# A change to a kernel

A Trainium2 kernel in raw Bass for eight cores. Each change is traced through the code before it is run; then its result is given, and at the end why.

## The inputs

From the reference program:

~~~python
kernel_name = 'mk_seq_postln_d1_jaxref_1024_54949a'
def setup_inputs(seed: int = 0):
    np.random.seed(seed)
    _w = jnp.asarray
    def _L0_attn_setup():
        import jax, jax.numpy as jnp
        import numpy as np
        DT = 1.0
        N_HEAD = 16
        key = jax.random.key(seed)
        ks = jax.random.split(key, 10)
        B, T, D = (2, 2048, 1024)
        s = 1.0 / np.sqrt(D)
        return {'x': jax.random.normal(ks[0], (B, T, D), dtype=jnp.float32), 'Wq': jax.random.uniform(ks[1], (D, D), jnp.float32, -s, s), 'bq': jnp.zeros((D,), jnp.float32), 'Wk': jax.random.uniform(ks[2], (D, D), jnp.float32, -s, s), 'bk': jnp.zeros((D,), jnp.float32), 'Wv': jax.random.uniform(ks[3], (D, D), jnp.float32, -s, s), 'bv': jnp.zeros((D,), jnp.float32), 'Wo': jax.random.uniform(ks[4], (D, D), jnp.float32, -s, s), 'bo': jnp.zeros((D,), jnp.float32), 'alpha': jnp.float32(0.01)}
    _L0_attn_in = _L0_attn_setup()
    def _L0_ffn_setup():
        import jax, jax.numpy as jnp
        import numpy as np
        BLOCK = 16
        _GRID = jnp.array([0.0, 0.5, 1.0, 1.5, 2.0, 3.0, 4.0, 6.0], dtype=jnp.float32)
        _MID = jnp.array([0.25, 0.75, 1.25, 1.75, 2.5, 3.5, 5.0], dtype=jnp.float32)
        def fp4_quant_dequant(x):
            shape = x.shape
            xb = x.reshape(shape[:-1] + (shape[-1] // BLOCK, BLOCK))
            scale = jnp.max(jnp.abs(xb), axis=-1, keepdims=True) / 6.0
            scale = jnp.maximum(scale, jnp.float32(1e-12))
            xn = xb / scale
            idx = jnp.searchsorted(_MID, jnp.abs(xn))
            q = _GRID[idx] * jnp.sign(xn) * scale
            return q.reshape(shape)
        def fp4_linear(x, w):
            xq = fp4_quant_dequant(x)
            wq = fp4_quant_dequant(w)
            return jnp.einsum('bsk,nk->bsn', xq, wq)
        key = jax.random.key(seed)
        k1, k2, k3, k4 = jax.random.split(key, 4)
        H, I = (1024, 2816)
        x = jax.random.normal(k1, (4, 4096, H), dtype=jnp.float32)
        w_gate = jax.random.normal(k2, (I, H), dtype=jnp.float32) * 0.02
        w_up = jax.random.normal(k3, (I, H), dtype=jnp.float32) * 0.02
        w_down = jax.random.normal(k4, (H, I), dtype=jnp.float32) * 0.02
        return {'x': x, 'w_gate': w_gate, 'w_up': w_up, 'w_down': w_down}
    _L0_ffn_in = _L0_ffn_setup()
    _d = {
        "L0_attn_x": _L0_attn_in["x"],
        "L0_attn_Wq": _L0_attn_in["Wq"],
        "L0_attn_bq": _L0_attn_in["bq"],
        "L0_attn_Wk": _L0_attn_in["Wk"],
        "L0_attn_bk": _L0_attn_in["bk"],
        "L0_attn_Wv": _L0_attn_in["Wv"],
        "L0_attn_bv": _L0_attn_in["bv"],
        "L0_attn_Wo": _L0_attn_in["Wo"],
        "L0_attn_bo": _L0_attn_in["bo"],
        "L0_attn_alpha": _L0_attn_in["alpha"],
        "L0_ffn_w_gate": _L0_ffn_in["w_gate"],
        "L0_ffn_w_up": _L0_ffn_in["w_up"],
        "L0_ffn_w_down": _L0_ffn_in["w_down"],
    }
    _x0 = _d["L0_attn_x"]
    _d["L0_attn_x"] = jax.random.normal(jax.random.fold_in(jax.random.key(seed), 1), (8, 2048, 1024), dtype=_x0.dtype)
    del _x0
    return _d
~~~

## The kernel

This version passes the check below. Parts that the changes do not touch are left out, as marked.

~~~python
import numpy as np
import concourse.bass as bass
import concourse.mybir as mybir
from concourse.bass_utils import run_bass_kernel_spmd
from contextlib import ExitStack
F32 = mybir.dt.float32
BF16 = mybir.dt.bfloat16
U16 = mybir.dt.uint16
AF = mybir.ActivationFunctionType
ALU = mybir.AluOpType
AX = mybir.AxisListType
T = 2048
D = 1024
NP = 8
NTT = T // 128
NCT = D // 128
QC = 512
NQC = T // QC
I_FF = 2816
HF = I_FF // 2
NIT = I_FF // 128
EPS = 1e-5
S_MUL = 2.0 ** 63 / 6.0
S_MIN = 1e-12 * 2.0 ** 63
X_MUL = (1.0 - 2.0 ** -24) * 2.0 ** -63
Q_MUL = 2.0 ** 63
UNITS = [(hp, qc) for hp in range(NP) for qc in range(NQC)]
NU = len(UNITS)
def unit_steps(qc):
    di = [4 * qc + i for i in range(4)]
    nd = [("N", k) for k in range(NTT) if k not in di]
    return (nd[0:3] + [("F", di[0], di[1])] + nd[3:6] + [("D", di[0], di[1])]
            + nd[6:9] + [("F", di[2], di[3])] + nd[9:12] + [("D", di[2], di[3])])
STEPS = [unit_steps(qc) for _, qc in UNITS]
S_RANK = [j - (j > 7) for j in range(16)]
FIRST_JOBS = []
# ... lines 37 to 41 left out
FIRST_BANK = (4, 5, 0, 1, 2, 3)
# ... lines 43 to 59 left out
JOBS = unit_jobs()
JOB_STEP = [[4 * (i * 4 // len(js)) for i in range(len(js))] for js in JOBS]
PASS_STEP = (0, 0, 0, 1, 1, 1, 2, 2)
ALL_JOBS = FIRST_JOBS + [job for js in JOBS for job in js]
PROJ_NO = {job: i + 1 for i, job in enumerate(ALL_JOBS)}
KV_NO = {job: i + 1 for i, job in enumerate(j for j in ALL_JOBS if j[0] != "Q")}
Q_NO = {job[1:]: i + 1 for i, job in enumerate(j for j in ALL_JOBS if j[0] == "Q")}
PB, DB = 4, 5
NPROJ = len(ALL_JOBS)
def bank_before(job):
    i = PROJ_NO[job] - 1
    if i < 6:
        return None
    if i < len(FIRST_JOBS):
        return ALL_JOBS[i - 6]
    return ALL_JOBS[12] if i == len(FIRST_JOBS) else ALL_JOBS[i - 1]
def v_no(g, kt):
    return KV_NO[("V", g, kt - kt % 2)]
CHUNKS = [(("g", "u")[i], n, 0) for n in range(NIT) for i in range(2)]
CHUNKS += [("d", n, h) for n in range(8) for h in range(2)]
NCH = len(CHUNKS)
Q_COST = (1.22, 0.25, 0.56, 1.23, 0.69, 0.43, 1.23)
def chunk_cols(k):
    return HF if CHUNKS[k][0] == "d" else D
def quant_cost(n, F):
    return Q_COST[n] * (1 if n == 1 else F / 1024.0) + 0.11
def step_cost(u, j):
    c = 0.75 * (j % 4 == 1)
    if j == 0 and u > 0:
        c += 0.75 * (2 if u > 24 else 1)
    if j == 6 and u > 1:
        c += 1.5
    for i, job in enumerate(JOBS[u]):
        if job[0] == "Q":
            c += 0.8 * (3 if 0 < job[2] < 3 else 2) * (j == JOB_STEP[u][i] + 4)
        else:
            c += 0.8 * (j == JOB_STEP[u][i] + 2)
    return c
def quant_plan():
    per, ends, k, n, have = [], [], 0, 0, 0.0
    for g in range(16 * NU):
        have += STEP_US - step_cost(g // 16, g % 16)
        count = 0
        while k < NCH and have > 0.5 * quant_cost(n, chunk_cols(k)):
            have -= quant_cost(n, chunk_cols(k))
            count += 1
            n += 1
            if n == 7:
                ends.append(g)
                k, n = k + 1, 0
        per.append(count)
    assert k == NCH, (k, n)
    return per, ends
STEP_US = 1.43
QUANT_OPS, QUANT_END = quant_plan()
SEG = [(0, 4), (4, 4), (8, 3), (11, 4), (15, 4), (19, 3)]
def chunk_after(u, j):
    return min([k for k in range(NCH) if QUANT_END[k] >= 16 * u + j] or [NCH - 1])
GATE_LOADS = {}
for _c, _at in ((1, (24, 5)), (2, (25, 5)), (3, (26, 5)), (4, (28, 9))):
    GATE_LOADS.setdefault(chunk_after(*_at), []).append(_c)
W_SLOT = [5, 6, 7, 8] + [k % 6 for k in range(NTT - 4)]
W_TURN = [W_SLOT[:t + 1].count(W_SLOT[t]) for t in range(NTT)]
W_ALL = [W_SLOT.count(s) for s in range(9)]
RING = [("X", 1), ("X", 2), ("X", 3)]
for _t in range(NTT):
# ... lines 126 to 128 left out
RING_NO = {use: i for i, use in enumerate(RING)}
RING_LOADS = {use: sum(i % 3 == n % 3 for i in range(3, n + 1)) for n, use in enumerate(RING)}
def ring_stores(n):
    return sum(i % 3 == n % 3 and RING[i][0] == "D" for i in range(n + 1))
FQ = [("X", 0), ("X", 1), ("X", 2), ("X", 3)]
for _t in range(NTT):
# ... lines 135 to 137 left out
FQ_AT = {c: 7 * i for i, c in enumerate(FQ)}
class Once:
    def __init__(self, e):
        self.e = e
        self.made = {}
    def wait_ge(self, sem, n):
        if n > self.made.get(sem, 0):
            self.e.wait_ge(sem, n)
            self.made[sem] = n
class Pump:
    def __init__(self):
        self.waiting = []
        self.count = {}
    def add(self, name, steps):
        self.waiting.append((name, steps))
        self.count[name] = 0
    def one(self):
        name, steps = self.waiting[0]
        cost = next(steps)
        self.count[name] += 1
        if self.count[name] == 7:
            self.waiting.pop(0)
        return cost
    def run(self, us):
        while self.waiting and us > 0.5:
            us -= self.one()
    def until(self, name, n):
        while self.count[name] < n:
            self.one()
def build_program():
    nc = bass.Bass("TRN2", target_bir_lowering=False)
    dram = lambda n, s, dt=F32, kind="ExternalInput": nc.dram_tensor(n, s, dt, kind=kind).ap()
# ... lines 170 to 200 left out
    def chunk_dram(k):
        kind, n, h = CHUNKS[k]
        if kind == "g":
            return wg_r[n], wgs_d[n]
        if kind == "u":
            return wu_r[n], wus_d[n]
        return wd_r[n, :, h * HF:(h + 1) * HF], wds_d[n, :, h * HF:(h + 1) * HF]
    es = ExitStack()
    with es:
        sem = lambda n: es.enter_context(nc.semaphore(n))
# ... lines 211 to 227 left out
        s_silu = sem("silu")
        s_acc = sem("acc")
        s_outn = sem("outn")
        s_fin = sem("fin")
        s_set = sem("setup")
        s_one = sem("ones0")
        s_xv = sem("xv")
        s_vv = sem("vv")
        s_kv = sem("kv")
        s_qv = sem("qv")
        s_sd = sem("sd")
        s_avc1 = sem("avc1")
        s_div = sem("div")
        s_wq = sem("wquant")
        s_row = sem("row")
        s_mul = sem("mul")
        s_fq = sem("fquant")
        s_res = sem("res")
        s_last = sem("lastrow")
        s_iota = sem("iota")
        s_ones1 = sem("ones1")
        s_rec = sem("rec")
        s_pn = sem("pnorm")
        s_fn = sem("fnorm")
        d_c = sem("dC")
        d_bv = sem("dBV")
        d_bo = sem("dBO")
        d_x = [sems(f"dX{h}", 4) for h in range(2)]
        d_v0 = sems("dV0", 2)
        d_qk = sems("dQK", 2)
        d_v = sems("dV", 2)
        d_den = sem("dDen")
        d_cd = sem("dCD")
        d_rec = sem("dRec")
        d_bc = sem("dBC")
        d_wl = sems("dWL", 2)
        d_wt = sems("dWT", 2)
        d_ws = sems("dWS", 2)
        d_wo = sem("dWO")
# ... lines 267 to 276 left out
        BASE = 16384
        KB = 1024
        def sb(name, cols, dt, off):
            size = cols * (4 if dt == F32 else 2)
            assert off % 32 == 0 and BASE + off + size <= 229344, (name, off, size)
            return nc.alloc_sbuf_tensor_at(name, [128, cols], dt, offset=BASE + off).ap()
        O_C = 0
        O_X = 17 * KB
        O_AT = O_X + 32 * KB
        O_R1 = O_AT + 32 * KB
        O_R2 = O_R1 + 44 * KB
        O_EV = O_R2 + 48 * KB
        O_QZ = O_EV + 10 * KB
# ... lines 290 to 307 left out
        sclA = tab[:, 1932:1944]
        xT = sb("xTs", NCT * T, BF16, O_X).rearrange("p (q c t) -> p q c t", q=NQC, t=QC)
        attnT = sb("attnT", NP * T, BF16, O_AT).rearrange("p (c t) -> p c t", t=T)
        wqk = [[sb(f"wqk{s}{w}", NCT * 128, BF16, O_R1 + (2 * s + w) * 2 * KB)
                .rearrange("p (c m) -> p c m", m=128) for w in range(2)] for s in range(2)]
        wvs = [sb(f"wvs{i}", NCT * 256, BF16, O_R1 + (8 + 4 * i) * KB).rearrange(
            "p (c m) -> p c m", m=256) for i in range(2)]
        VW = NTT * 4 * 144
        Vt = [sb("V0", VW, BF16, O_R1 + 16 * KB), sb("V1", VW, BF16, O_R2)]
        VV = [v.rearrange("p (k n d) -> p k n d", n=4, d=144) for v in Vt]
        KT = [sb("KT0", T, BF16, O_R1 + 34 * KB), sb("KT1", T, BF16, O_R2 + 18 * KB)]
        QR = [[sb(f"Q{i}{n}", QC, BF16, o + n * KB) for n in range(4)]
              for i, o in enumerate((O_R2 + 22 * KB, O_R2 + 26 * KB, O_R1 + 38 * KB))]
        PTR = 5
        PT = [sb(f"PT{i}", 2 * QC, BF16, O_R2 + (30 + 2 * i) * KB) for i in range(PTR)]
        SD = [sb(f"SD{i}", 2 * QC, F32, O_R2 + (40 + 4 * i) * KB) for i in range(2)]
        AVs = [[sb(f"AV{h}{i}", QC, F32, O_EV + (4 * i + 2 * h) * KB) for h in range(2)]
               for i in range(2)]
        recD = sb("recD", QC, F32, O_EV + 8 * KB)
        wst = [sb(f"wst{i}", HF, F32, O_QZ + 5632 * i) for i in range(2)]
        wqo = [sb(f"wqo{i}", HF, BF16, O_QZ + 11264 + 2816 * i) for i in range(2)]
        wtr = [sb(f"wtr{i}", HF, BF16, O_QZ + 16896 + 2816 * i) for i in range(2)]
        qr = sb("qr", 88, F32, O_QZ + 22528)
        qs = sb("qs", 88, F32, O_QZ + 22880)
        xst = [sb(f"xst{i}", NCT * QC, F32, o) for i, o in enumerate(
            (O_AT, O_AT + 16 * KB, O_R2, O_R2 + 30 * KB))]
        vst = sb("vst", NCT * 256, F32, O_QZ)
        bof = sb("bof", D, F32, O_EV)
        boh = sb("boh", D, F32, O_EV + 4 * KB)
        ring = [sb(f"ring{i}", D, F32, O_X + 4 * KB * i) for i in range(4)]
        wo = sb("wos", NCT * D, BF16, O_X + 16 * KB).rearrange("p (c d) -> p c d", d=D)
        wdT = sb("wdT", NIT * D, BF16, O_X + 20 * KB).rearrange(
            "p (q i d) -> p q i d", i=NIT, d=128)
        wgT = sb("wgT", NIT * D, BF16, O_R1).rearrange("p (n c i) -> p n c i", c=NCT, i=128)
        wuT = sb("wuT", NIT * D, BF16, O_R1 + 44 * KB).rearrange(
            "p (n c i) -> p n c i", c=NCT, i=128)
        O_Z = O_R1 + 88 * KB
# ... lines 345 to 348 left out
        hqT = [sb(f"hqT{i}", I_FF, BF16, O_Z + 26624 + 5632 * i).rearrange(
            "p (i t) -> p i t", t=128) for i in range(2)]
        wrow = [sb(f"wrow{i}", D, F32, O_QZ + 4 * KB * i) for i in range(5)] + ring
        HB_WAS = ((), (0,), (0, 1))
        HQ_WAS = ((1, 2), (2,))
        HQT_WAS = ((3, 4), (4,))
        assert O_QZ == O_Z + 14 * KB
        stat2 = sb("stat2", 64, F32, O_C + 3 * KB)
        sg = [sb(f"sg{i}", QC, F32, O_C + 5 * KB + 2 * KB * i) for i in range(2)]
        x1q = [sb(f"x1q{i}", D, BF16, O_C + 9 * KB + 2 * KB * i) for i in range(2)]
        junk = sb("junk", D, BF16, O_C + 13 * KB)
        fr = sb("fr", 88, F32, O_C + 15 * KB)
        fs = sb("fs", 88, F32, O_C + 15 * KB + 384)
        ps = es.enter_context(nc.psum_tensor("ps", [128, 4096], F32)).ap()
# ... lines 363 to 368 left out
        proj_bank = lambda job: bank(
            FIRST_BANK[(PROJ_NO[job] - 1) % 6] if PROJ_NO[job] <= len(FIRST_JOBS) else PB)
        flat = lambda a: a.rearrange("p n c i -> p n (c i)")
        def stripe_of(u, j):
            if STEPS[u][j][0] == "F":
                return 3
            return 1 if STEPS[u][j][1] < 4 * UNITS[u][1] else 2
        blk = lambda a: a.rearrange("p (b k) -> p b k", k=16)
        bcast = lambda a: a.unsqueeze(2).broadcast_to([128, a.shape[1], 16])
        quant_ops = (
            lambda e, x, o, r, s: e.tensor_reduce(
                out=r, in_=blk(x), axis=AX.X, op=ALU.max, apply_absolute_value=True),
            lambda e, x, o, r, s: e.tensor_scalar(
                out=s, in0=r, scalar1=S_MUL, scalar2=S_MIN, op0=ALU.mult, op1=ALU.max),
            lambda e, x, o, r, s: e.reciprocal(out=r, in_=s),
# ... lines 384 to 394 left out
        def pe(e):
            w = Once(e)
            def wait_bank(job):
                old = bank_before(job)
                if old is not None and old[0] == "Q":
                    w.wait_ge(s_qv, Q_NO[old[1:]])
                elif old is not None:
                    w.wait_ge(s_kv, KV_NO[old])
# ... lines 403 to 437 left out
            def proj_pass(job, i):
                (proj_v if job[0] == "V" else proj_qk)(job, i)
            def score(u, kt, half, n, q0, q1, out):
                r0 = 64 * half
                return e.matmul(
                    out=out, lhsT=KT[UNITS[u][0] % 2][r0:r0 + 64, kt * 128:(kt + 1) * 128],
                    rhs=QR[u % 3][n][r0:r0 + 64, q0:q1], start=True, stop=True,
                    tile_position=(r0, 0))
            def diag_half(u, j):
                hp, qc = UNITS[u]
                b, h = j // 4, j % 4
                if h == 0:
                    if u + b > 0:
                        w.wait_ge(s_sd, 4 * u + b)
                    else:
                        w.wait_ge(s_kv, KV_NO[ALL_JOBS[13]])
                    w.wait_ge(s_q0, Q_NO[(hp, qc)])
                    w.wait_ge(s_kv, KV_NO[("K", hp, qc)])
                else:
                    w.wait_ge(s_diag, 8 * u + 2 * b + 1)
# ... lines 458 to 460 left out
            def score_step(u, j):
# ... lines 462 to 468 left out
                else:
                    w.wait_ge(s_kv, max(KV_NO[k] for k in FIRST_JOBS if k[0] != "Q"))
                    w.wait_ge(s_qv, Q_NO[(0, 2)])
                w.wait_ge(s_qv, Q_NO[(hp, qc)])
                for k in st[1:]:
                    w.wait_ge(s_kv, KV_NO[("K", hp, k // 4)])
# ... lines 475 to 526 left out
            for j in (14, 15):
                av_step(NU - 1, j)
            w.wait_ge(s_exp, 16 * NU)
            w.wait_ge(d_wo, 64)
            for tt in range(NTT):
                y = ps_y[tt % 2]
                if tt >= 2:
                    w.wait_ge(s_row, tt - 1)
                w.wait_ge(s_div, 2 * (NU - 4 + tt // 4) + 2)
                for c in range(2):
                    e.matmul(out=y[:, 512 * c:512 * c + 512], lhsT=one33[0:33, :],
# ... lines 538 to 546 left out
            def gate_up(tt, ci):
                n0, nn = SEG[ci]
                n = 6 * tt + ci
                F = 128 * nn
# ... lines 551 to 565 left out
                else:
                    w.wait_ge(s_avc0, NU)
                    w.wait_ge(s_avc1, NU)
                for i in range(NCT):
                    mm = e.matmul(out=ps_u[n % 2][:, 0:F], lhsT=x1qT[tt % 2][:, i, :],
# ... lines 571 to 573 left out
            def down(tt):
# ... lines 575 to 586 left out
                for it, c in order:
                    if it == NIT // 2:
                        w.wait_ge(d_ht[1][tt % 2], 16 * (tt // 2 + 1))
                    mm = e.matmul(
                        out=y[:, 512 * c:512 * c + 512], lhsT=hqT[tt % 2][:, it, :],
                        rhs=wdT[:, 4 * c:4 * c + 4, it, :], start=(it == 0),
                        stop=(it == NIT - 1))
                    if it == NIT - 1 and (c == 1 or last):
                        mm.then_inc(s_down, 1)
            for tt in range(NTT):
                for ci in range(6):
                    gate_up(tt, ci)
                if tt > 0:
                    down(tt - 1)
            down(NTT - 1)
        def dve(e):
            w = Once(e)
            def weight_quant():
                for k in range(NCH):
                    s, F = k % 2, chunk_cols(k)
                    x, o = wst[s][:, 0:F], wqo[s][:, 0:F]
                    for n in range(7):
                        if n == 0:
                            w.wait_ge(d_wl[s], 16 * (k // 2 + 1))
                        if n == 4 and k >= 2:
                            w.wait_ge(d_wt[s], 16 * (k // 2))
                        w.wait_ge(s_wq, 7 * k + n)
                        quant_ops[n](e, x, o, qr[:, 0:F // 16], qs[:, 0:F // 16]).then_inc(s_wq, 1)
                        yield quant_cost(n, F)
            def x1_quant(tt):
                s = tt if tt < 4 else 1 + RING_NO[("X", tt)] % 3
                at, x, o = FQ_AT[("X", tt)], ring[s], x1q[tt % 2]
                for n in range(7):
                    if n == 0 and tt < 4:
                        w.wait_ge(d_x1[W_SLOT[tt]], 16)
                    elif n == 0:
                        w.wait_ge(d_ring[s - 1], 16 * RING_LOADS[("X", tt)])
                    if n == 4 and tt >= 2:
                        w.wait_ge(d_xt[tt % 2], 16 * (tt // 2))
                    w.wait_ge(s_fq, at + n)
                    quant_ops[n](e, x, o, fr[:, 0:64], fs[:, 0:64]).then_inc(s_fq, 1)
                    yield quant_cost(n, D)
            def h_quant(i):
                at, x, o = FQ_AT[("H", i)], hb[i % 3], hq[i % 2]
                for n in range(7):
                    if n == 0:
                        w.wait_ge(s_mul, 3 * i + 3)
                    if n == 4 and i >= 2:
                        w.wait_ge(d_ht[i % 2][(i // 2 - 1) % 2], 16 * ((i // 2 - 1) // 2 + 1))
                    if n == 4 and i < 2:
                        for r in HQ_WAS[i]:
                            w.wait_ge(d_x1[r], 16 * W_ALL[r])
                    w.wait_ge(s_fq, at + n)
                    quant_ops[n](e, x, o, fr, fs).then_inc(s_fq, 1)
                    yield quant_cost(n, HF)
            e.memset(Vt[0].rearrange("p (k d) -> p k d", d=72)[:, :, 64:72], 1.0).then_inc(s_one, 1)
            e.memset(one33, 1.0).then_inc(s_set, 1)
            w.wait_ge(d_c, 48)
            e.tensor_scalar(out=bq8, in0=bqs, scalar1=0.125, scalar2=None,
                            op0=ALU.mult).then_inc(s_set, 1)
            e.tensor_scalar(out=aneg, in0=aneg, scalar1=-1.0, scalar2=None,
                            op0=ALU.mult).then_inc(s_set, 1)
            w.wait_ge(s_iota, 8)
            e.scalar_tensor_tensor(out=tab, in0=tab, scalar=-1.0, in1=tab, op0=ALU.mult,
                                   op1=ALU.max).then_inc(s_set, 1)
            e.memset(bo33[0:64, :], 0.0).then_inc(s_set, 1)
# ... lines 653 to 662 left out
            e.tensor_scalar(out=tab[:, 384:1920], in0=tab[:, 384:1920], scalar1=0.125,
                            scalar2=None, op0=ALU.mult).then_inc(s_set, 1)
            def cast_x(c):
                w.wait_ge(d_x[1][c], 16)
                for i in range(2):
                    lo = slice(2048 + 1024 * i, 3072 + 1024 * i)
                    e.tensor_copy(out=xT[:, c].rearrange("p c t -> p (c t)")[:, lo],
                                  in_=xst[c][:, lo]).then_inc(s_xv, 1)
            def evac_kv(job):
                pt = proj_bank(job)
# ... lines 673 to 691 left out
            def evac_q(job):
                _, hp, c = job
                pt, qq = proj_bank(job), QR[(4 * hp + c) % 3]
                w.wait_ge(s_set, 10)
                w.wait_ge(s_q0, Q_NO[(hp, c)])
                kinds = [(n, st) for n, ok, st in ((3, True, strM), (1, c > 0, strB),
                                                   (2, c < 3, strA)) if ok]
                for n, st in kinds:
                    i = e.scalar_tensor_tensor(out=qq[n], in0=pt, scalar=bqs[:, hp:hp + 1],
                                               in1=st, op0=ALU.add, op1=ALU.mult)
                i.then_inc(s_qv, 1)
            def scale_diag(u, b):
                n = b // 2
                x0 = 128 * (1 - b % 2)
                w.wait_ge(s_diag, 8 * u + 2 * b + 2)
                if u > 0 and b % 2 == 0:
                    w.wait_ge(s_exp, 16 * (u - 1) + 8 * n + 8)
                e.tensor_tensor(
                    out=SD[n][:, 512 * (b % 2):512 * (b % 2) + 512].rearrange(
                        "p (h q) -> p h q", h=2),
                    in0=bank(DB).rearrange("p (h q) -> p h q", h=2),
                    in1=toep[:, x0:x0 + 256].unsqueeze(1).broadcast_to([128, 2, 256]),
                    op=ALU.mult).then_inc(s_sd, 1)
            def copy_av(u):
                w.wait_ge(s_av, 16 * u + 16)
                if u >= 2:
                    w.wait_ge(s_div, 2 * (u - 2) + 2)
                if u >= 24:
                    e.tensor_copy(out=AVs[u % 2][0], in_=ps_av[0]).then_inc(s_avc0, 1)
                e.tensor_copy(out=AVs[u % 2][1], in_=ps_av[1]).then_inc(s_avc1, 1)
            def divide(u):
                hp, qc = UNITS[u]
                w.wait_ge(d_bc, 32 * (u + 1))
                for h in range(2):
                    lo = slice(64 * h, 64 * h + 64)
                    e.tensor_tensor(out=attnT[lo, hp, qc * QC:(qc + 1) * QC],
                                    in0=AVs[u % 2][h][lo, :], in1=recD[lo, :],
                                    op=ALU.mult).then_inc(s_div, 1)
            cast_x(0)
            w.wait_ge(d_v0[1], 16)
            for i in range(2):
                lo = slice(1024 + 512 * i, 1536 + 512 * i)
                e.tensor_copy(out=wvs[0].rearrange("p c m -> p (c m)")[:, lo],
                              in_=vst[:, lo]).then_inc(s_vv, 1)
            for i, job in enumerate(FIRST_JOBS):
                if i in (3, 7, 11):
                    cast_x((i + 1) // 4)
                (evac_q if job[0] == "Q" else evac_kv)(job)
            wq = weight_quant()
            for u in range(NU):
                for j in range(16):
                    if j % 4 == 1:
                        scale_diag(u, j // 4)
                    if j == 0 and u > 0:
                        copy_av(u - 1)
                    if j == 6 and u > 1:
                        divide(u - 2)
                    for job, m in zip(JOBS[u], JOB_STEP[u]):
                        if job[0] == "Q" and j == m + 4:
                            evac_q(job)
                        if job[0] != "Q" and j == m + 2:
                            evac_kv(job)
                    for _ in range(QUANT_OPS[16 * u + j]):
                        next(wq)
            copy_av(NU - 1)
            pump = Pump()
            for tt in range(NTT):
                if tt in (3, 7):
                    divide(NU - 2 + tt // 7)
                row = wrow[W_SLOT[tt]]
                w.wait_ge(d_row[W_SLOT[tt]], 16 * W_TURN[tt])
                w.wait_ge(s_wo, tt + 1)
                e.tensor_tensor(out=row, in0=ps_y[tt % 2], in1=row, op=ALU.add).then_inc(s_row, 1)
                for n, at in enumerate((2, 3, 6, 8)):
                    if tt == at:
                        pump.add(("X", n), x1_quant(n))
                if tt > 2:
                    pump.run(2.6)
            pump.until(("X", 3), 7)
            def product(tt, ci):
                n0, nn = SEG[ci]
                n, half, F = 6 * tt + ci, ci // 3, 128 * nn
                hi = 2 * tt + half
                c0 = (n0 - 11 * half) * 128
                if ci % 3 == 0 and hi >= 3:
                    pump.until(("H", hi - 3), 5)
                    w.wait_ge(s_fq, FQ_AT[("H", hi - 3)] + 5)
                if ci % 3 == 0 and hi < 3:
                    w.wait_ge(s_div, 2 * NU)
                    for r in HB_WAS[hi]:
                        w.wait_ge(d_x1[r], 16 * W_ALL[r])
                w.wait_ge(s_silu, n + 1)
                w.wait_ge(s_up, n + 1)
                e.tensor_tensor(out=hb[hi % 3][:, c0:c0 + F], in0=sg[n % 2][:, 0:F],
                                in1=ps_u[n % 2][:, 0:F], op=ALU.mult).then_inc(s_mul, 1)
            def add_row(tt):
                use = ("D", tt)
                row = ring[1 + RING_NO[use] % 3]
                w.wait_ge(d_ring[RING_NO[use] % 3], 16 * RING_LOADS[use])
                w.wait_ge(s_down, tt + 1)
                e.tensor_tensor(out=row, in0=ps_y[tt % 2], in1=row, op=ALU.add).then_inc(s_res, 1)
            for tt in range(NTT):
                pump.until(("X", tt), 7)
                for ci in range(6):
                    product(tt, ci)
                    if ci % 3 == 2:
                        pump.add(("H", 2 * tt + ci // 3), h_quant(2 * tt + ci // 3))
                    if ci == 5 and 4 <= tt + 2 < NTT:
                        pump.add(("X", tt + 2), x1_quant(tt + 2))
                    pump.run(0.216 * 4 * SEG[(ci + 1) % 6][1] - 0.75 if ci < 5 else 8.5)
# ... lines 802 to 809 left out
            for h in range(2):
# ... lines 811 to 814 left out
                w.wait_ge(s_last, 2 * h + 1)
                e.bn_stats(out=stat2[:, 6 * h:6 * h + 6], in_=row[:, lo]).then_inc(s_last, 1)
            w.wait_ge(s_last, 4)
            e.bn_aggr(out=stat2[:, 12:14], in_=stat2[:, 0:12]).then_inc(s_last, 1)
            w.wait_ge(s_last, 5)
            e.tensor_scalar(out=stat2[:, 0:1], in0=stat2[:, 12:13], scalar1=-1.0, scalar2=None,
                            op0=ALU.mult).then_inc(s_last, 1)
            e.tensor_scalar(out=stat2[:, 1:2], in0=stat2[:, 13:14], scalar1=EPS, scalar2=None,
                            op0=ALU.add).then_inc(s_last, 1)
# ... lines 824 to 827 left out
        def act(e):
# ... lines 829 to 831 left out
            def cast_x(c):
                w.wait_ge(d_x[0][c], 16)
                for i in range(2):
                    lo = slice(1024 * i, 1024 * i + 1024)
                    e.activation(out=xT[:, c].rearrange("p c t -> p (c t)")[:, lo],
                                 in_=xst[c][:, lo], func=AF.Identity).then_inc(s_xa, 1)
            def plain_q(job):
                _, hp, c = job
                w.wait_ge(s_set, 2)
                w.wait_ge(s_proj, PROJ_NO[job])
                if 4 * hp + c >= 3:
                    w.wait_ge(s_score, 14 * (4 * hp + c - 2))
                    w.wait_ge(s_diag, 8 * (4 * hp + c - 2))
                e.activation(out=QR[(4 * hp + c) % 3][0], in_=proj_bank(job), func=AF.Identity,
                             bias=bq8[:, hp:hp + 1], scale=0.125).then_inc(s_q0, 1)
# ... lines 847 to 873 left out
            def copy_av(u):
                w.wait_ge(s_av, 16 * u + 16)
                if u >= 2:
                    w.wait_ge(s_div, 2 * (u - 2) + 2)
                e.activation(out=AVs[u % 2][0], in_=ps_av[0], func=AF.Identity).then_inc(s_avc0, 1)
            cast_x(0)
            w.wait_ge(d_v0[0], 16)
# ... lines 881 to 895 left out
            def load_up(c):
                n0, nn = SEG[c]
                w.wait_ge(d_ws[0], 16 * NCH // 2)
                w.wait_ge(d_ws[1], 16 * NCH // 2)
                w.wait_ge(s_av, 16 * NU)
                e.dma_start(out=flat(wuT[:, n0:n0 + nn]),
                            in_=wus_r[:, n0:n0 + nn, :]).then_inc(d_wu[c], 16)
            def norm_row(tt):
                row, o = wrow[W_SLOT[tt]], 16 * (tt % 4)
                w.wait_ge(s_pn, 6 * tt + 6)
                e.activation(out=row, in_=row, func=AF.Identity, scale=stat2[:, o + 6:o + 7],
                             bias=stat2[:, o + 7:o + 8]).then_inc(s_x1, 1)
            def row_sums(tt):
                row, o = wrow[W_SLOT[tt]], 16 * (tt % 4)
                w.wait_ge(s_row, tt + 1)
                w.wait_ge(s_accw, 2 * tt)
                e.activation(out=junk, in_=row, func=AF.Identity,
                             accum_out=stat2[:, o:o + 1]).then_inc(s_accw, 1)
                w.wait_ge(s_accw, 2 * tt + 1)
                e.activation(out=junk, in_=row, func=AF.Square,
                             accum_out=stat2[:, o + 1:o + 2]).then_inc(s_accw, 1)
            def silu(tt, ci):
                n, F = 6 * tt + ci, 128 * SEG[ci][1]
                w.wait_ge(s_gate, n + 1)
                if n >= 2:
                    w.wait_ge(s_mul, n - 1)
                e.activation(out=sg[n % 2][:, 0:F], in_=ps_g[n % 2][:, 0:F],
                             func=AF.Silu).then_inc(s_silu, 1)
            def sums(tt):
                row, o = ring[1 + RING_NO[("D", tt)] % 3], 8 * (tt % 8)
                w.wait_ge(s_res, tt + 1)
                if tt > 0:
                    w.wait_ge(s_acc, 2 * tt)
                e.activation(out=junk, in_=row, func=AF.Identity,
                             accum_out=stat[:, o:o + 1]).then_inc(s_acc, 1)
                w.wait_ge(s_acc, 2 * tt + 1)
                e.activation(out=junk, in_=row, func=AF.Square,
                             accum_out=stat[:, o + 1:o + 2]).then_inc(s_acc, 1)
            def norm_out(tt):
                row, o = ring[1 + RING_NO[("D", tt)] % 3], 8 * (tt % 8)
                w.wait_ge(s_fn, 6 * tt + 6)
                e.activation(out=row, in_=row, func=AF.Identity, scale=stat[:, o + 6:o + 7],
                             bias=stat[:, o + 7:o + 8]).then_inc(s_outn, 1)
            w.wait_ge(s_exp, 16 * NU)
            row_sums(0)
            for tt in range(NTT - 1):
# ... lines 942 to 945 left out
            for tt in range(NTT):
                for ci in range(6):
                    silu(tt, ci)
                    if tt == 0 and ci == 0:
                        norm_row(NTT - 1)
                    if tt >= 2 and ci == 1:
                        norm_out(tt - 2)
                if tt >= 1:
# ... lines 954 to 959 left out
        def pool(e):
            w = Once(e)
            def load_qk(hp):
                if hp >= 2:
                    w.wait_ge(s_proj, PROJ_NO[("Q", hp - 2, 3)])
                for i, h in enumerate((wq_h, wk_h)):
                    e.dma_start(out=wqk[hp % 2][i], in_=h[hp].rearrange(
                        "p (c m) -> p c m", m=128)).then_inc(d_qk[hp % 2], 16)
            def load_v(g):
                if g >= 2:
                    w.wait_ge(s_proj, PROJ_NO[("V", g - 2, NTT - 2)])
                e.dma_start(out=wvs[g % 2], in_=wv_h[g].rearrange(
                    "p (c m) -> p c m", m=256)).then_inc(d_v[g % 2], 16)
            def iota(c0, c1, pattern, base, cm):
                e.iota(out=tab[:, c0:c1], pattern=pattern, base=base, channel_multiplier=cm,
                       allow_small_or_imprecise_dtypes=True).then_inc(s_iota, 1)
# ... lines 976 to 981 left out
            iota(1920, 1932, [[128, 12]], 128, -1)
            iota(1932, 1944, [[128, 12]], 1, 1)
            e.memset(nhalf, -0.5)
            e.memset(none8, -1.0).then_inc(s_iota, 1)
            w.wait_ge(d_x[0][2], 16)
            load_qk(1)
            load_v(1)
            w.wait_ge(s_xa, 6)
            w.wait_ge(s_xv, 6)
            e.memset(Vt[1].rearrange("p (k d) -> p k d", d=72)[:, :, 64:72], 1.0).then_inc(s_ones1, 1)
            load_v(2)
            w.wait_ge(s_iota, 8)
            def reciprocals(u):
                s = u % 2
                w.wait_ge(s_avc0, u + 1)
                w.wait_ge(s_avc1, u + 1)
                for h, r in enumerate((64, 56)):
                    e.dma_start(out=den_d[s:s + 1, h * QC:(h + 1) * QC],
                                in_=AVs[s][h][r:r + 1, :]).then_inc(d_den, 16)
                w.wait_ge(d_den, 32 * (u + 1))
                w.wait_ge(s_rec, u)
                e.dma_start(out=cD, in_=den_d[s].rearrange("(p j) -> p j", j=8)).then_inc(d_cd, 16)
                w.wait_ge(d_cd, 16 * (u + 1))
                w.wait_ge(d_rec, 16 * u)
                e.tensor_tensor(out=cR, in0=cD, in1=none8, op=ALU.pow).then_inc(s_rec, 1)
                w.wait_ge(s_rec, u + 1)
                e.dma_start(out=rec_d[s].rearrange("(p j) -> p j", j=8), in_=cR).then_inc(d_rec, 16)
            def spread(u):
                w.wait_ge(d_rec, 16 * (u + 1))
                w.wait_ge(s_div, 2 * u)
                for h in range(2):
                    e.dma_start(out=recD[64 * h:64 * h + 64, :],
                                in_=rec_d[u % 2:u % 2 + 1, h * QC:(h + 1) * QC]
                                .broadcast_to([64, QC])).then_inc(d_bc, 16)
            def load_wo(i):
                w.wait_ge(s_proj, NPROJ)
                e.dma_start(out=wo[:, 2 * i:2 * i + 2],
                            in_=wo_r[:, 2 * i:2 * i + 2]).then_inc(d_wo, 16)
            for u in range(NU):
                for job in JOBS[u - 1] if u > 0 else ():
                    if job[0] == "Q" and job[2] == 3 and job[1] + 2 < NP:
                        load_qk(job[1] + 2)
                    if job == ("V", 1, NTT - 2):
                        load_v(3)
                if u == 30:
                    load_wo(0)
                    load_wo(1)
                if u > 0:
                    reciprocals(u - 1)
                    spread(u - 1)
                if u == 30:
                    load_wo(2)
                    load_wo(3)
            reciprocals(NU - 1)
            def six_ops(c, done, n):
                e.tensor_scalar(out=c(2), in0=c(0), scalar1=-1.0 / D, scalar2=0.0, op0=ALU.mult,
                                op1=ALU.add).then_inc(done, 1)
                w.wait_ge(done, n + 1)
                e.tensor_scalar(out=c(3), in0=c(1), scalar1=1.0 / D, scalar2=EPS, op0=ALU.mult,
                                op1=ALU.add).then_inc(done, 1)
                w.wait_ge(done, n + 2)
                e.tensor_tensor(out=c(4), in0=c(2), in1=c(2), op=ALU.mult).then_inc(done, 1)
                w.wait_ge(done, n + 3)
                e.tensor_tensor(out=c(5), in0=c(3), in1=c(4), op=ALU.subtract).then_inc(done, 1)
                w.wait_ge(done, n + 4)
                e.tensor_tensor(out=c(6), in0=c(5), in1=nhalf, op=ALU.pow).then_inc(done, 1)
                w.wait_ge(done, n + 5)
                e.tensor_tensor(out=c(7), in0=c(2), in1=c(6), op=ALU.mult).then_inc(done, 1)
            def row_norm(tt):
                o = 16 * (tt % 4)
                w.wait_ge(s_accw, 2 * tt + 2)
                six_ops(lambda i: stat2[:, o + i:o + i + 1], s_pn, 6 * tt)
            def store_x1(tt):
                s = W_SLOT[tt]
                w.wait_ge(s_x1, tt + 1)
                e.dma_start(out=x1_r[tt], in_=wrow[s]).then_inc(d_x1[s], 16)
            for tt in range(NTT):
                row_norm(tt)
                if tt == 2:
                    spread(NU - 1)
                store_x1(tt)
            for tt in range(NTT - 1):
                o = 8 * (tt % 8)
                w.wait_ge(s_acc, 2 * tt + 2)
                six_ops(lambda i: stat[:, o + i:o + i + 1], s_fn, 6 * tt)
                s = RING_NO[("D", tt)] % 3
                w.wait_ge(s_outn, tt + 1)
                e.dma_start(out=out_r[tt], in_=ring[1 + s]).then_inc(d_out[s], 16)
            n0 = 6 * (NTT - 1)
            w.wait_ge(s_last, 7)
            e.tensor_tensor(out=stat2[:, 14:15], in0=stat2[:, 1:2], in1=nhalf,
                            op=ALU.pow).then_inc(s_fn, 1)
            w.wait_ge(s_fn, n0 + 1)
            e.tensor_tensor(out=stat2[:, 15:16], in0=stat2[:, 0:1], in1=stat2[:, 14:15],
                            op=ALU.mult).then_inc(s_fn, 1)
            w.wait_ge(s_fin, 1)
            e.dma_start(out=out_r[NTT - 1][:, 0:512],
                        in_=ring[1 + RING_NO[("D", NTT - 1)] % 3][:, 0:512]).then_inc(d_fin[0], 16)
        def sp(e):
# ... lines 1081 to 1085 left out
            def load_x(c):
                for h in range(2):
                    lo = slice(2048 * h, 2048 * h + 2048)
                    e.dma_start(out=xst[c][:, lo], in_=xT_h[c][:, lo]).then_inc(d_x[h][c], 16)
            load_x(0)
            for h in range(2):
                lo = slice(1024 * h, 1024 * h + 1024)
                e.dma_start(out=vst[:, lo], in_=wv_h[0][:, lo]).then_inc(d_v0[h], 16)
            e.dma_start(out=bvb, in_=bv_h).then_inc(d_bv, 16)
            for c in range(1, 4):
                load_x(c)
            def load_chunk(k):
                F = chunk_cols(k)
                if k >= 2:
                    w.wait_ge(s_wq, 7 * (k - 2) + 5)
                else:
                    w.wait_ge(s_va, 2)
                    w.wait_ge(s_vv, 2)
                e.dma_start(out=wst[k % 2][:, 0:F], in_=chunk_dram(k)[0]).then_inc(d_wl[k % 2], 16)
            def load_gate(c):
                n0, nn = SEG[c]
                w.wait_ge(d_ws[0], 16 * NIT)
                w.wait_ge(d_ws[1], 16 * NIT)
                if c == 0:
                    w.wait_ge(s_proj, NPROJ)
                if c == 1:
                    w.wait_ge(s_proj, PROJ_NO[("V", 3, NTT - 2)])
# ... lines 1113 to 1122 left out
            def load_row(tt):
# ... lines 1124 to 1126 left out
                elif tt < 9:
                    w.wait_ge(s_wq, 7 * NCH)
                    w.wait_ge(d_ws[0], 16 * NCH // 2)
                    w.wait_ge(d_ws[1], 16 * NCH // 2)
                else:
                    w.wait_ge(d_x1[s], 16 * (W_TURN[tt] - 1))
                    if tt == 9:
                        w.wait_ge(s_fq, FQ_AT[("X", 0)] + 5)
                e.dma_start(out=wrow[s], in_=x_r[tt]).then_inc(d_row[s], 16)
            load_chunk(0)
            load_chunk(1)
            for k in range(NCH):
                s, F = k % 2, chunk_cols(k)
                if k + 2 < NCH:
                    load_chunk(k + 2)
                w.wait_ge(s_wq, 7 * k + 7)
                if k >= 2:
                    w.wait_ge(d_ws[s], 16 * (k // 2))
                e.dma_start_transpose(
                    out=wtr[s][:, 0:F].rearrange("p (c i) -> p c i", i=128),
                    in_=wqo[s][:, 0:F]).then_inc(d_wt[s], 16)
                w.wait_ge(d_wt[s], 16 * (k // 2 + 1))
                e.dma_start(out=chunk_dram(k)[1], in_=wtr[s][:, 0:F]).then_inc(d_ws[s], 16)
                for c in GATE_LOADS.get(k, ()):
                    load_gate(c)
            for tt in range(4):
                load_row(tt)
            w.wait_ge(s_exp, 16 * 30 + 10)
# ... lines 1155 to 1157 left out
            def load_ring(use):
                n = RING_NO[use]
                s, tt = n % 3, use[1]
                if RING[n - 3][0] == "X":
                    w.wait_ge(s_fq, FQ_AT[RING[n - 3]] + 5)
                else:
                    w.wait_ge(d_out[s], 16 * ring_stores(n - 3))
                w.wait_ge(d_x1[W_SLOT[tt]], 16 * W_TURN[tt])
                e.dma_start(out=ring[1 + s], in_=x1_r[tt]).then_inc(d_ring[s], 16)
            def turn_x1(tt):
                w.wait_ge(s_fq, FQ_AT[("X", tt)] + 7)
                if tt >= 2:
                    w.wait_ge(s_up, 6 * (tt - 1))
                else:
                    w.wait_ge(s_exp, 16 * NU)
                e.dma_start_transpose(out=x1qT[tt % 2], in_=x1q[tt % 2]).then_inc(d_xt[tt % 2], 16)
            def turn_h(tt, half):
                w.wait_ge(s_fq, FQ_AT[("H", 2 * tt + half)] + 7)
                if tt >= 2:
                    w.wait_ge(s_down, tt - 1)
                else:
                    for r in HQT_WAS[tt]:
                        w.wait_ge(d_x1[r], 16 * W_ALL[r])
                e.dma_start_transpose(out=hqT[tt % 2][:, 11 * half:11 * half + 11, :],
                                      in_=hq[half]).then_inc(d_ht[half][tt % 2], 16)
# ... lines 1183 to 1218 left out
def kernel(L0_attn_x, L0_attn_Wq, L0_attn_bq, L0_attn_Wk, L0_attn_bk,
# ... lines 1220 to 1223 left out
    B = x.shape[0]
    def pairs(w):
        return f32(np.asarray(w).T.reshape(NCT, 128, NP, 128).transpose(2, 1, 0, 3)
                   .reshape(NP, 128, NCT * 128))
    ins = {
# ... lines 1229 to 1235 left out
        "bv_b": f32(np.tile(np.asarray(L0_attn_bv).reshape(1, D), (128, 1))),
        "bo_b": f32(np.asarray(L0_attn_bo).reshape(1, D)),
        "alpha_b": f32(np.tile(np.asarray(L0_attn_alpha).reshape(1, 1), (128, 1))),
# ... lines 1239 to 1248 left out
~~~

## The check

Each version is built for the chip and then run in the instruction-level simulator with its race detector on. The run must end, and the outputs must be finite and agree with the reference within bounds. A version can fail by a data race, a semaphore race, a deadlock, NaN or inf, wrong values, a read of memory that it has not written, or a refusal by the build. The simulator fills memory that was never written with NaN and refuses most reads of bytes that still belong to an earlier tile.

## Change 1, to the kernel above

~~~diff
--- before.py
+++ after.py
@@ -95,22 +95,29 @@
         else:
             c += 0.8 * (j == JOB_STEP[u][i] + 2)
     return c
+QUANT_ORDER = [(b - m, n) for b in range(NCH + 1)
+               for m, n in ((0, 0), (1, 4), (0, 1), (1, 5), (0, 2), (1, 6), (0, 3))
+               if 0 <= b - m < NCH]
+WQ_AT = {op: i + 1 for i, op in enumerate(QUANT_ORDER)}
 def quant_plan():
-    per, ends, k, n, have = [], [], 0, 0, 0.0
+    per, ends, i, have = [], [], 0, 0.0
     for g in range(16 * NU):
         have += STEP_US - step_cost(g // 16, g % 16)
         count = 0
-        while k < NCH and have > 0.5 * quant_cost(n, chunk_cols(k)):
-            have -= quant_cost(n, chunk_cols(k))
+        while i < len(QUANT_ORDER):
+            k, n = QUANT_ORDER[i]
+            cost = quant_cost(n, chunk_cols(k))
+            if have <= 0.5 * cost:
+                break
+            have -= cost
             count += 1
-            n += 1
-            if n == 7:
+            i += 1
+            if n == 6:
                 ends.append(g)
-                k, n = k + 1, 0
         per.append(count)
-    assert k == NCH, (k, n)
+    assert i == len(QUANT_ORDER), i
     return per, ends
-STEP_US = 1.43
+STEP_US = 1.38
 QUANT_OPS, QUANT_END = quant_plan()
 SEG = [(0, 4), (4, 4), (8, 3), (11, 4), (15, 4), (19, 3)]
 def chunk_after(u, j):
@@ -237,7 +244,6 @@
         s_qv = sem("qv")
         s_sd = sem("sd")
         s_avc1 = sem("avc1")
-        s_div = sem("div")
         s_wq = sem("wquant")
         s_row = sem("row")
         s_mul = sem("mul")
@@ -247,6 +253,7 @@
         s_iota = sem("iota")
         s_ones1 = sem("ones1")
         s_rec = sem("rec")
+        s_div = sem("div")
         s_pn = sem("pnorm")
         s_fn = sem("fnorm")
         d_c = sem("dC")
@@ -327,8 +334,8 @@
         wst = [sb(f"wst{i}", HF, F32, O_QZ + 5632 * i) for i in range(2)]
         wqo = [sb(f"wqo{i}", HF, BF16, O_QZ + 11264 + 2816 * i) for i in range(2)]
         wtr = [sb(f"wtr{i}", HF, BF16, O_QZ + 16896 + 2816 * i) for i in range(2)]
-        qr = sb("qr", 88, F32, O_QZ + 22528)
-        qs = sb("qs", 88, F32, O_QZ + 22880)
+        qr = [sb(f"qr{i}", 88, F32, O_QZ + 22528 + 352 * i) for i in range(2)]
+        qs = [sb(f"qs{i}", 88, F32, O_QZ + 23232 + 352 * i) for i in range(2)]
         xst = [sb(f"xst{i}", NCT * QC, F32, o) for i, o in enumerate(
             (O_AT, O_AT + 16 * KB, O_R2, O_R2 + 30 * KB))]
         vst = sb("vst", NCT * 256, F32, O_QZ)
@@ -602,17 +609,17 @@
         def dve(e):
             w = Once(e)
             def weight_quant():
-                for k in range(NCH):
+                for k, n in QUANT_ORDER:
                     s, F = k % 2, chunk_cols(k)
-                    x, o = wst[s][:, 0:F], wqo[s][:, 0:F]
-                    for n in range(7):
-                        if n == 0:
-                            w.wait_ge(d_wl[s], 16 * (k // 2 + 1))
-                        if n == 4 and k >= 2:
-                            w.wait_ge(d_wt[s], 16 * (k // 2))
-                        w.wait_ge(s_wq, 7 * k + n)
-                        quant_ops[n](e, x, o, qr[:, 0:F // 16], qs[:, 0:F // 16]).then_inc(s_wq, 1)
-                        yield quant_cost(n, F)
+                    if n == 0:
+                        w.wait_ge(d_wl[s], 16 * (k // 2 + 1))
+                    if n == 4 and k >= 2:
+                        w.wait_ge(d_wt[s], 16 * (k // 2))
+                    if n > 0:
+                        w.wait_ge(s_wq, WQ_AT[(k, n - 1)])
+                    quant_ops[n](e, wst[s][:, 0:F], wqo[s][:, 0:F], qr[s][:, 0:F // 16],
+                                 qs[s][:, 0:F // 16]).then_inc(s_wq, 1)
+                    yield
             def x1_quant(tt):
                 s = tt if tt < 4 else 1 + RING_NO[("X", tt)] % 3
                 at, x, o = FQ_AT[("X", tt)], ring[s], x1q[tt % 2]
@@ -719,14 +726,6 @@
                 if u >= 24:
                     e.tensor_copy(out=AVs[u % 2][0], in_=ps_av[0]).then_inc(s_avc0, 1)
                 e.tensor_copy(out=AVs[u % 2][1], in_=ps_av[1]).then_inc(s_avc1, 1)
-            def divide(u):
-                hp, qc = UNITS[u]
-                w.wait_ge(d_bc, 32 * (u + 1))
-                for h in range(2):
-                    lo = slice(64 * h, 64 * h + 64)
-                    e.tensor_tensor(out=attnT[lo, hp, qc * QC:(qc + 1) * QC],
-                                    in0=AVs[u % 2][h][lo, :], in1=recD[lo, :],
-                                    op=ALU.mult).then_inc(s_div, 1)
             cast_x(0)
             w.wait_ge(d_v0[1], 16)
             for i in range(2):
@@ -744,8 +743,6 @@
                         scale_diag(u, j // 4)
                     if j == 0 and u > 0:
                         copy_av(u - 1)
-                    if j == 6 and u > 1:
-                        divide(u - 2)
                     for job, m in zip(JOBS[u], JOB_STEP[u]):
                         if job[0] == "Q" and j == m + 4:
                             evac_q(job)
@@ -756,8 +753,6 @@
             copy_av(NU - 1)
             pump = Pump()
             for tt in range(NTT):
-                if tt in (3, 7):
-                    divide(NU - 2 + tt // 7)
                 row = wrow[W_SLOT[tt]]
                 w.wait_ge(d_row[W_SLOT[tt]], 16 * W_TURN[tt])
                 w.wait_ge(s_wo, tt + 1)
@@ -991,14 +986,25 @@
             e.memset(Vt[1].rearrange("p (k d) -> p k d", d=72)[:, :, 64:72], 1.0).then_inc(s_ones1, 1)
             load_v(2)
             w.wait_ge(s_iota, 8)
-            def reciprocals(u):
+            def divide(u):
+                hp, qc = UNITS[u]
+                w.wait_ge(d_bc, 32 * (u + 1))
+                for h in range(2):
+                    lo = slice(64 * h, 64 * h + 64)
+                    e.tensor_tensor(out=attnT[lo, hp, qc * QC:(qc + 1) * QC],
+                                    in0=AVs[u % 2][h][lo, :], in1=recD[lo, :],
+                                    op=ALU.mult).then_inc(s_div, 1)
+            def denominators(u):
                 s = u % 2
                 w.wait_ge(s_avc0, u + 1)
                 w.wait_ge(s_avc1, u + 1)
                 for h, r in enumerate((64, 56)):
                     e.dma_start(out=den_d[s:s + 1, h * QC:(h + 1) * QC],
                                 in_=AVs[s][h][r:r + 1, :]).then_inc(d_den, 16)
+            def reciprocals(u):
+                s = u % 2
                 w.wait_ge(d_den, 32 * (u + 1))
+                w.wait_ge(s_div, 2 * u)
                 w.wait_ge(s_rec, u)
                 e.dma_start(out=cD, in_=den_d[s].rearrange("(p j) -> p j", j=8)).then_inc(d_cd, 16)
                 w.wait_ge(d_cd, 16 * (u + 1))
@@ -1027,12 +1033,18 @@
                     load_wo(0)
                     load_wo(1)
                 if u > 0:
+                    denominators(u - 1)
+                    if u > 1:
+                        divide(u - 2)
                     reciprocals(u - 1)
                     spread(u - 1)
                 if u == 30:
                     load_wo(2)
                     load_wo(3)
+            denominators(NU - 1)
+            divide(NU - 2)
             reciprocals(NU - 1)
+            spread(NU - 1)
             def six_ops(c, done, n):
                 e.tensor_scalar(out=c(2), in0=c(0), scalar1=-1.0 / D, scalar2=0.0, op0=ALU.mult,
                                 op1=ALU.add).then_inc(done, 1)
@@ -1057,9 +1069,10 @@
                 e.dma_start(out=x1_r[tt], in_=wrow[s]).then_inc(d_x1[s], 16)
             for tt in range(NTT):
                 row_norm(tt)
-                if tt == 2:
-                    spread(NU - 1)
                 store_x1(tt)
+                if tt == 1:
+                    divide(NU - 1)
+                    w.wait_ge(s_div, 2 * NU)
             for tt in range(NTT - 1):
                 o = 8 * (tt % 8)
                 w.wait_ge(s_acc, 2 * tt + 2)
@@ -1097,7 +1110,7 @@
             def load_chunk(k):
                 F = chunk_cols(k)
                 if k >= 2:
-                    w.wait_ge(s_wq, 7 * (k - 2) + 5)
+                    w.wait_ge(s_wq, WQ_AT[(k - 2, 4)])
                 else:
                     w.wait_ge(s_va, 2)
                     w.wait_ge(s_vv, 2)
@@ -1139,7 +1152,7 @@
                 s, F = k % 2, chunk_cols(k)
                 if k + 2 < NCH:
                     load_chunk(k + 2)
-                w.wait_ge(s_wq, 7 * k + 7)
+                w.wait_ge(s_wq, WQ_AT[(k, 6)])
                 if k >= 2:
                     w.wait_ge(d_ws[s], 16 * (k // 2))
                 e.dma_start_transpose(
~~~

### Trace

1. Hunks in order.
 - `QUANT_ORDER`, `WQ_AT`, `quant_plan`, `STEP_US`: the weight-quantisation ops of neighbouring chunks are interleaved, and the plan budget falls from 1.43 to 1.38.
 - `s_div` is declared after `s_rec`.
 - `qr` and `qs` become pairs.
 - `weight_quant`: new order and new `s_wq` waits.
 - `divide` leaves `dve`, with both call sites.
 - `pool`: gains `divide`; `reciprocals` is split into `denominators` and `reciprocals` with an added `s_div` wait; the tail order changes.
 - `sp`: the two `s_wq` thresholds become `WQ_AT` lookups.

2. Order table. Block b lists (b,0),(b-1,4),(b,1),(b-1,5),(b,2),(b-1,6),(b,3). Block 0 gives (0,0..3) at 1..4. Block 1 gives (1,0)=5, (0,4)=6, (1,1)=7, (0,5)=8, (1,2)=9, (0,6)=10, (1,3)=11. Block 60 gives (59,4),(59,5),(59,6) = 418..420. NCH is 44+16=60, so the total is 420. `load_row` waits `7 * NCH` = 420, which is still the last op.

3. Does `assert i == len(QUANT_ORDER)` hold at 1.38? A 1024-column chunk costs 5.61+0.77=6.38; a 1408-column chunk about 8.39. The total is about 415. The budget is 512*1.38=706.6. Step costs are 96 (diagonals), 28.5 (AV copies), 45 (j==6, still charged) and evacuations. All 32 Q, 32 K and 32 V jobs would cost about 115, less the first jobs. `bank_before` uses `ALL_JOBS[12]`, so at least 13 are outside `JOBS`. Even with the full 115, about 422 remains, which exceeds 415. The loop is greedy, so the assertion holds.

4. Do the gate loads still come late enough? `load_gate` waits `d_ws[0]` and `d_ws[1]` at 16*22, so chunks 42 and 43 must have been stored by the same SP queue. The key is the first k with `QUANT_END[k] >= 389`; it must be at least 43. Steps 0..388 provide 536.8, less 72.75, 18, 33 and at most about 102 of evacuation: about 311. Reaching (42,6), with (43,0..2) issued before it, costs about 277. So (42,6) ends before step 389 and the key is 43 or more. No self-wait follows. The rest of `load_gate` is left out; after (k,6), eight ops remain before (k+3,0) needs SP, and by then DVE has passed `copy_av(23)`, which waits `s_av` 384. The printed `c == 1` wait is on the V projections for head pairs 6 and 7, which units from 24 consume.

5. Space and aliasing. O_QZ = 183*1024 = 187392. `qs[1]` ends at 23232+704=23936, so the top is 16384+187392+23936=227712, below 229344. Offsets 22528, 22880, 23232 and 23584 are multiples of 32. `hqT[1]` covers O_QZ+17920..23552 and overlaps `qr`, `qs[0]`. `turn_h` waits `d_x1[4]`, whose row was loaded only after `s_wq` 420, so quantisation has ended. Lines 290 to 307 are left out, so another tenant there cannot be checked.

6. Quantisation hazards. Chunk 2 op 0 writes `qr[0]` with only the `d_wl[0]` wait of 32. That load waited `WQ_AT[(0,4)]` = 6, and (0,4) itself waited for (0,3). Is `qr[0]` read after op 3? Ops 3 to 6 are partly left out; the reciprocal r fits op 3's multiply and s fits the final scaling. `qs[0]` is rewritten by (2,1), which waits `WQ_AT[(2,0)]` = 12, beyond (0,6)=10. Reads follow writes through `WQ_AT[(k, n - 1)]`; all increments come from DVE, which the Trainium skill describes as strict FIFO, so a count names one op.

7. Staging buffers. `load_chunk(k)` waits (k-2,4), the last read of `wst` by the old threshold 7(k-2)+5. Op 4 waits `d_wt[s]` at 16*(k//2), releasing `wqo`. Cycle test at b: (b,0) needs the load issued after (b-2,4), in block b-1. (b-1,4) needs the transpose of b-3, whose (b-3,6) is in block b-2. Both lie earlier in DVE order. The generator yields 420 times and the plan calls it 420 times.

8. Divide on Pool. Operands are fp32 `AVs`, fp32 `recD` and bf16 `attnT`, all SBUF, partitions 0-63 or 64-127 for all three. GpSimd runs `tensor_tensor` and touches no PSUM, so this is legal. Each core works on its own partitions, so one core does not need another's result.

9. Waits that went with the removed DVE block: `d_bc` moves along. The place behind `cast_x` and the AV copies in DVE's program is lost. `attnT` overlays `xst[0]` and `xst[1]`; are their casts finished? Pool waits `s_xa` 6 and `s_xv` 6, covering chunks 0 to 2 on both engines. `AVs` writes are covered by `denominators(u)` waiting `s_avc0` and `s_avc1` at u+1, one trip before `divide(u)`.

10. Pool loop by hand. At u=1: denominators(0), reciprocals(0) (`s_div` 0), spread(0). At u=2: denominators(1), divide(0) with `d_bc` 32, raising `s_div` to 2; reciprocals(1) needs 2; spread(1) needs 2. DVE `copy_av(2)` at unit 3 waits `s_div` 2, already produced by trip 2. At u=20: denominators(19) needs copy_av(19), which waits 2*17+2=36, produced by divide(17) in trip 19. No ring of waits appears.
 `copy_av(u+2)` overwrites AVs read by the `den_d` DMA; divide(u) comes after the `d_den` wait of reciprocals(u), so `s_div` covers that DMA. `rec_d` rewritten in reciprocals(u) follows divide(u-1), which waited `d_bc` 32u, beyond spread(u-2).

11. Trip u=30 holds `load_wo(0)`, waiting `s_proj` NPROJ, ahead of divide(28). Can projections need divide(28)? Its first consumer is copy_av(30), at unit 31. Q for unit 31 must be projected before unit 31 scores, and unit 30's AV banks need only copy_av(29), hence divide(27) from trip 29. PE therefore reaches NPROJ.

12. Tail. denominators(31) needs copy_av(31), which waits 60, reached by divide(29) in trip 31. divide(30) gives 62, reciprocals(31) and spread(31) pass. Rows 0 and 1 need PE `tt` 0 and 1, with `s_div` 58. Then divide(31) gives 64. PE asks 60, 62 and 64 at tt 4, 8 and 12, later. DVE `product` waits `2 * NU` before `hb` overwrites `AVs` and `recD`. Every `s_div` increment now comes from Pool; the moved declaration only changes its position. The code using positions, if any, is left out.

13. Weighing. No fault is found in printed code. The riskiest new access is Pool's read of `AVs`/`recD` and write of `attnT`; `w.wait_ge(d_bc, 32 * (u + 1))` with the earlier `s_avc0`/`s_avc1` waits closes it. The remaining doubt lies in left-out quantisation ops, gate waits and semaphore setup. The forecast is a pass.

Verdict before the run: it passes the check (chance of passing: 86 in 100).

### Result

The version passed the check.

## Why change 1 passed

A near version failed with a data race:

~~~text
RaceCondition: Serialization hazard (Pool instruction with Q7 core 0 reading SBUF partitions 64-79 then Pool instruction with Q7 core 4 reading SBUF partitions 64-79): the earlier instruction is Pool instruction #33 and engine Pool is only synchronized with Pool instructions through #24 when the current instruction issues; two Q7 cores both reading, or both writing, the same 16 SBUF partitions at the same time can corrupt data and hang the Pool engine (seen on trn2 hardware). Make the Pool engine wait for the earlier instruction's completion before it issues the current one.
Earlier instruction:
[cut]
~~~

From that version to this one:

~~~diff
--- before.py
+++ after.py
@@ -1005,4 +1005,5 @@
                 s = u % 2
                 w.wait_ge(d_den, 32 * (u + 1))
+                w.wait_ge(s_div, 2 * u)
                 w.wait_ge(s_rec, u)
                 e.dma_start(out=cD, in_=den_d[s].rearrange("(p j) -> p j", j=8)).then_inc(d_cd, 16)
@@ -1072,4 +1073,5 @@
                 if tt == 1:
                     divide(NU - 1)
+                    w.wait_ge(s_div, 2 * NU)
             for tt in range(NTT - 1):
                 o = 8 * (tt % 8)
~~~

The riskiest place is where `divide`, now on Pool, meets the next Pool compute instruction. The rule comes from the near version's message: two Q7 cores may not both read, or both write, the same 16 partitions at once. Cores are counted from the operand's start partition, and the Trainium skill adds that consecutive Pool instructions are no barrier between cores.

The h=1 half of `divide` starts at partition 64, so core 0 reads 64-79. `cD` has 1024/8 = 128 partitions, so in the `ALU.pow` instruction core 4 reads 64-79. That is the shape of the message. It names no lines, but among the printed Pool compute instructions only that half of `divide` starts a read at 64, and the next Pool compute instruction after it in the loop is the pow. Number 33 is too early for the tail, which follows thirty `divide` calls of two instructions each, so the pair is a `divide(u)` and the pow of `reciprocals(u + 1)`, first met as `divide(0)` and the pow of `reciprocals(1)`.

The added `w.wait_ge(s_div, 2 * u)` stands before that pow; after `divide(u - 1)` the count is exactly 2u. `spread` has the same wait, but only after the pow. The second added line, `w.wait_ge(s_div, 2 * NU)`, does this between `divide(NU - 1)` and `row_norm(2)`; that site failing alone is not run.

The other direction is closed too: `reciprocals` waits `s_rec` u+1 after each pow, and `store_x1(1)` waits `s_x1`, which follows `s_pn` 12. In the kernel before the change `divide` ran on DVE, so no such pair existed.

On a chip. No chip run of this version is shown, and a pass in the simulator leaves that open.

The trace in hindsight. The forecast was right, but the real risk was not closed. Step 8 is false: "Each core works on its own partitions". In the h=1 half core 0 serves 64-79, which core 4 serves in the pow. Step 13 names the right access but credits `d_bc`, `s_avc0` and `s_avc1`; the line that orders the cores is the `s_div` wait. Step 10 counted that wait (`reciprocals(1)` needs 2) only for deadlock. The budget, address and semaphore counts of the other steps recount correctly where they rest on printed lines. Steps 4, 5, 6 and 12 rested partly on left-out lines (`load_gate` and the first jobs, lines 290 to 307, quantisation ops 3 to 6, the semaphore setup); the pass settles those doubts for the simulator only.

To carry over. When a compute instruction moves to Pool on operands that start above partition 0, recount its Q7 cores from that start, and look for a completion wait or an explicit drain between it and any Pool instruction, earlier or later, in which another core reads the same 16 partitions that it reads, or writes the same 16 that it writes.
